# A change to a kernel

A Trainium2 kernel in raw Bass. Each change is traced through the code before it is run; then its result is given, and at the end why.

## The inputs

From the reference program:

~~~python
kernel_name = 'mk_seq_preln_d2_jaxref_r4_7e42b8'
~~~

The reference program's inputs, by name, type and shape:

~~~text
L0_attn_x: float32 [8, 1024, 256]
L0_attn_w_qkv: float32 [256, 768]
L0_attn_w_out: float32 [256, 256]
L0_ffn_proj: float32 [256, 16]
L0_ffn_C1: float32 [16, 128]
L0_ffn_Win1: float32 [257, 128]
L0_ffn_Wout1: float32 [1024, 128]
L0_ffn_C2: float32 [16, 128]
L0_ffn_Win2: float32 [1025, 128]
L0_ffn_Wout2: float32 [256, 128]
L1_attn_Wq_down: float32 [256, 1024]
L1_attn_Wk_down: float32 [256, 1024]
L1_attn_Wv_down: float32 [256, 1024]
L1_attn_Wq_up_c: float32 [64, 8]
L1_attn_Wq_up_e: float32 [64, 8]
L1_attn_Wk_up_c: float32 [64, 8]
L1_attn_Wk_up_e: float32 [64, 8]
L1_attn_Wv_up: float32 [64, 16]
L1_attn_Wc: float32 [256, 256]
L1_ffn_Ws1: float32 [256, 128]
L1_ffn_Ws2: float32 [128, 256]
L1_ffn_W1: float32 [8, 256, 128]
L1_ffn_W2: float32 [8, 128, 256]
L1_ffn_Wr: float32 [256, 8]
~~~

## The kernel

This version passes the check below. Parts that the changes do not touch are left out, as marked.

~~~python
import concourse.bass as bass
from concourse import mybir
from concourse.alu_op_type import AluOpType as ALU
from contextlib import ExitStack
F32 = mybir.dt.float32
BF16 = mybir.dt.bfloat16
ACT = mybir.ActivationFunctionType
AX = mybir.AxisListType
P = 128
BANK = 512
LN_EPS = 1e-5
NEG = -1.0e30
LOWEST = -3.0e38
B, T, D = 8, 1024, 256
H = 16
DH = D // H
TT = T // P
KD = D // P
NC = T // BANK
TPC = TT // NC
L = 64
E0, R, O = 16, 128, 1024
OC = O // P
NE, FE = 8, 128
# ... lines 25 to 45 left out
SETUP_COPIES = (11, 10)
PACK_S, PACK_T = True, True
BANKS = (0, 1, 2, 3, 4, 6, 7)
SETUP_BANKS = 5
# ... lines 50 to 55 stand in the diff
    return max(P * j, BANK * c), BANK * (c + 1)
def key_tiles(c):
    return range(TPC * (c + 1))
def attention_passes():
# ... lines 60 to 75 left out
def normalisation(n, b, c):
    return [([("rstd", n, b, c)], "+xn"), ([("norm", n, b, c, 0)], ""), ([("norm", n, b, c, 1)], ""),
            ([("xt", n, b, c, 0)], ""), ([("xt", n, b, c, 1)], "-xn")]
def projection(b, l, c):
    steps = normalisation(2 * l, b, c)
    for m in range(2):
        for w in range(2):
            steps += [([("qk_", b, l, c, m, w)], "" if m or w else "+scratch"), ([("qk", b, l, c, m, w)], "")]
    old = values_before(b, l, c)
    if old:
        steps.append(("after", ("pv", UNIT[old[0], old[1], NG - 1, old[2]], TT - 1)))
    for tp in range(TPC // 2):
        steps += [([("v_", b, l, c, tp)], ""), ([("v", b, l, c, tp)], "")]
    return steps + [("after", ("p2", b, l, c, 1, 0)), ("after", ("p2", b, l, c, 1, 1)), ([], "-scratch")]
def splits(b, l, c, w):
    steps = []
    for m in range(2):
        steps.append(("after", ("qk", b, l, c, m, w)))
        steps += [([(kind, b, l, c, m, w)], "") for kind in (("rot", "add", "p0") if l else ()) + ("rest", "p1", "p2")]
    return steps
def attended(b, l, c):
    steps = [([("yt", b, l, c, 0)], ""), ([("yt", b, l, c, 1)], "")]
    for tp in range(TPC // 2):
        steps += [([("ao_", b, l, c, tp)], ""), ([("ao", b, l, c, tp)], "")]
# ... lines 100 to 109 stand in the diff
    for tp in range(TPC // 2):
        steps.append(([("fo", b, c, tp)], "-scratch" if tp else ""))
# ... lines 112 to 118 stand in the diff
    before = [("after", ("out", n // NC, n % NC))] if n >= 0 else []
    return before + [([("load", b, c)], ""), ([("stat", b, c)], "")]
TIMES = {
    "most": (0.0, ("DVE", 0.19)), "mx": (0.0, ("POOL", 1.15)),
    "load": (0.0, ("SP", 6.0)), "stat": (0.0, ("DVE", 2.2)), "rstd": (0.0, ("POOL", 1.35)), "norm": (0.0, ("ACT", 0.8)),
    "xt": (0.44, ("ACT", 0.6)), "yt": (0.44, ("ACT", 0.6)), "qk_": (0.86,), "qk": (0.86, ("ACT", 0.9)),
# ... lines 125 to 141 stand in the diff
            for p, width in score_parts(i) for h in range(0, HG, packed(width))]
def packed(width):
    return {P: 4, 2 * P: 2}.get(width, 1) if PACK_S else 1
# ... lines 145 to 150 left out
def windows():
    out = [([], [], loaded(0, 0) + loaded(0, 1) + projection(0, 0, 0)), ([(0, 0, 0)], [], projection(0, 0, 1))]
    for b in range(B):
        more = b + 1 < B
        ahead = loaded(b + 1, 0) + projection(b + 1, 0, 0) if more else []
        second = (loaded(b + 1, 1) + projection(b + 1, 0, 1) if more else []) + [("after", ("fo", b, 1, 1))] + projection(b, 1, 1)
        first = [("after", ("fo", b, 0, 1))] + projection(b, 1, 0)
        if b:
            out.append(([(b, 0, 1)], attended(b, 0, 0) + attended(b - 1, 1, 0) + first_ffn(b, 0) + second_ffn(b - 1, 0), []))
            out.append(([(b - 1, 1, 1)], attended(b, 0, 1) + first_ffn(b, 1), first + ahead))
            out.append(([(b, 1, 0)] + ([(b + 1, 0, 0)] if more else []), attended(b - 1, 1, 1) + second_ffn(b - 1, 1), second))
        else:
            out.append(([(0, 0, 1)], attended(0, 0, 0) + first_ffn(0, 0), ahead + first))
            out.append(([(0, 1, 0), (1, 0, 0)], attended(0, 0, 1) + first_ffn(0, 1), second))
    out.append(([(B - 1, 1, 1)], attended(B - 1, 1, 0) + second_ffn(B - 1, 0), []))
    out.append(([], attended(B - 1, 1, 1) + second_ffn(B - 1, 1), []))
    return out
class Plan:
    def __init__(self):
        self.order, self.at = [], {}
        self.pe, self.busy = 0.0, {"ACT": 0.0, "DVE": 0.0, "POOL": 0.0, "SP": 0.0}
        self.chains, self.ready, self.locks = [[] for _ in range(5)], [0.0] * 5, {}
        self.free, self.used, self.place = [0.0 if b >= SETUP_BANKS else NEVER for b in BANKS], [0] * len(BANKS), {}
        self.ring, self.st, self.stepped, self.steps, self.pvs, self.held = [], [], 0, {}, [], []
        self.parts, self.rows, self.out, self.moving = {}, {}, {}, 0.0
        self.s_unit, self.s_items, self.waiting, self.outputs, self.s_first, self.loads = 0, score_items(0), [], [], {}, {}
        self.done, self.open, self.next_load = {}, [0, 0], 0
    def put(self, item, end):
        self.order.append(item)
        self.at[item] = end
# ... lines 181 to 202 left out
        for item in step[0]:
# ... lines 204 to 218 left out
    def give(self, n):
        items, lock = self.chains[n].pop(0)
        through = self.ready[n]
        start = self.ready[n]
        spent = 0.0
        for item in items:
# ... lines 225 to 246 left out
            if item[0] == "mx":
                self.waiting.append((item[1], time + MARGIN))
# ... lines 249 to 282 left out
    def score(self):
        item = self.s_items.pop(0)
        u, i, h, p = item[1:]
        width = dict(score_parts(i))[p]
# ... lines 287 to 327 left out
        self.steps[u, j] = end
# ... lines 329 to 342 left out
        if any(item not in self.at for item in values):
# ... lines 344 to 383 left out
def program_order():
# ... lines 385 to 402 left out
    while main or todo or any(plan.chains) or plan.held or plan.outputs:
# ... lines 404 to 444 left out
        if plan.waiting:
            choices.append((max(plan.waiting[0][1], plan.ring_time()), RANK['mt'], plan.max_rows, ()))
        if plan.outputs and plan.may_normalise(plan.outputs[0][0]):
            choices.append((max(plan.outputs[0][1], plan.ring_time()), RANK['nm'], plan.normalise, ()))
        for n in range(2, 5):
            if plan.head(n):
                choices.append((plan.chain_time(n), 9, "wait", ()))
        if plan.may_load(plan.next_load):
            choices.append((max(plan.parts[key] for key in needed(plan.next_load)), 9, "wait", ()))
        for n in range(2):
            time = plan.chain_time(n)
            if time is not None and not takes_time(plan.head(n)):
                choices.append((time, 9, "wait", ()))
# ... lines 458 to 510 left out
    for item in ORDER:
        if item[0] in kinds:
# ... lines 513 to 528 left out
for _kind, *_key in ORDER:
# ... lines 530 to 533 left out
    elif _kind == "fo" and _key[2] == TPC // 2 - 1:
        VAR[2, _key[0], _key[1]] = len(VAR)
ENT = ordinals("epow")
MT = ordinals("mt")
MOST = ordinals("most")
KEEP = ordinals("keep")
UP = ordinals("up")
# ... lines 541 to 549 left out
def turned_slot(key):
    return 1 if key[0] == "xt" and key[1] in (0, 2) else 0
def plan_transposed():
    before, kept, readers, last = {}, {}, {}, {}
    for item in ORDER:
        kind = item[0]
        if kind in ("xt", "yt") and item[4] == 0:
            key = item[:4]
            old = last.get(turned_slot(key))
            if old:
                before[key], kept[key] = readers[old], old
# ... lines 561 to 569 stand in the diff
    return before, kept
T_BEFORE, T_KEPT = plan_transposed()
def x_slot(b, c):
    return (NC * b + c) % X_SLOTS
# ... lines 574 to 577 left out
def transformer_kernel(nc, x_d, w_qkv_d, w_out_d, proj_d, c1_d, win1_d, wout1_d, c2_d, win2_d, wout2_d,
                       wqd_d, wkd_d, wvd_d, wquc_d, wque_d, wkuc_d, wkue_d, wvu_d, wc_d,
                       ws1_d, ws2_d, w1_d, w2_d, wr_d, cos_d, sin_d, kidx_d, out_d):
    ctx = ExitStack()
    with ctx:
        def sb(name, shape, dt=F32):
            return ctx.enter_context(nc.sbuf_tensor(name, shape, dt))
# ... lines 585 to 587 left out
        turned = sb("turned", [P, 2, KD, BANK])
        scratch = sb("scratch", [P, 8, BANK])
# ... lines 590 to 606 left out
        shift = sb("shift", [P, 4 * NC, TPC])
        minus = sb("minus", [P, 4 * NC, TPC])
        neg_half = sb("neg_half", [P, TPC])
# ... lines 610 to 624 stand in the diff
        sin = sb("sin", [P, T])
        ident = sb("ident", [P, P])
        ident_b = sb("ident_b", [P, P], BF16)
        mask_b = sb("mask_b", [P, BANK], BF16)
        kidx = sb("kidx", [P, 2, E0])
# ... lines 630 to 638 stand in the diff
        flag = sb("flag", [1, 1])
        flag_i = sb("flag_i", [1, 1], mybir.dt.int32)
# ... lines 641 to 647 stand in the diff
        z2 = scratch[:, 7]
        flat = probs[:].rearrange("p a h t -> p (a h t)")
        down = flat[:, 0:3 * KD * H * L].rearrange("p (w k n) -> p w k n", w=3, k=KD)
        dT = flat[:, 3 * KD * H * L:].rearrange("p (i d) -> p i d", d=D)
        early = scratch[:, 4:8].rearrange("p a n -> p (a n)")
        wo1_s = early[:, 0:O].rearrange("p (o r) -> p o r", r=R)
        wo2_s = early[:, O:O + KD * R].rearrange("p (o r) -> p o r", r=R)
        up = early[:, O + KD * R:O + KD * R + 3 * 2 * DH].rearrange("p (w n) -> p w n", w=3)
# ... lines 656 to 659 left out
        kept_d = nc.dram_tensor("kept", [B, NC, P, KD, BANK], F32)
# ... lines 661 to 701 left out
        a_ready = sem("a_ready")
# ... lines 703 to 710 left out
        dve_chain = sem("dve_chain")
# ... lines 712 to 720 left out
        def written(eng, key):
            b, n = PLACE[key]
            eng.wait_ge(full[b], n + 1)
        def arrived(eng, key):
            written(eng, key)
            return t_bank[PLACE[key][0]]
        def read_out(key):
            return drained[PLACE[key][0]]
        def in_sbuf(eng, key):
            b, n = PLACE[key]
            eng.wait_ge(drained[b], n + 1)
# ... lines 732 to 742 left out
        def _(sp):
# ... lines 744 to 763 left out
            def load_stack(u):
# ... lines 765 to 768 left out
                if u >= NBUF:
                    written(sp, last_transposed(u - NBUF, key_tiles(UNITS[u - NBUF][3])[-1]))
                loaded, i, n = stk_loaded[u % NBUF], u % NBUF, BANK * (c + 1)
                heads = slice(HG * g, HG * (g + 1))
                q = q_d[b][l][heads, :, :, BANK * c:BANK * (c + 1)]
                for r in range(2):
                    rows = slice(ROWS_T * r, ROWS_T * (r + 1))
# ... lines 776 to 781 left out
            def load_max(u):
                in_sbuf(sp, ("mt", u))
                sp.dma_start(stk_q[ROWS_S:ROWS, u % NBUF], mT[:]).then_inc(m_loaded, 16)
            def keep(b, c):
                for kd in range(KD):
                    in_sbuf(sp, ("xt", 3, b, c, kd))
                sp.dma_start(kept_d[b, c], turned[:, turned_slot(("xt", 3))]).then_inc(kept, 16)
            def store_x(b, c):
                in_sbuf(sp, ("down", b, c, 1))
# ... lines 791 to 794 left out
            for w, d in enumerate((wqd_d, wkd_d, wvd_d)):
                sp.dma_start(down[:, w], d.rearrange("(k p) n -> p k n", p=P)).then_inc(fold_loaded, 16)
# ... lines 797 to 800 left out
            for odd in range(2):
                part = up[L * odd:L * (odd + 1), :, DH * odd:DH * (odd + 1)]
                sp.dma_start(part[:, 0, 0:hd], wquc_d).then_inc(fold_loaded, 16)
                sp.dma_start(part[:, 0, hd:DH], wque_d).then_inc(fold_loaded, 16)
                sp.dma_start(part[:, 1, 0:hd], wkuc_d).then_inc(fold_loaded, 16)
                sp.dma_start(part[:, 1, hd:DH], wkue_d).then_inc(fold_loaded, 16)
# ... lines 807 to 820 stand in the diff
            assert len(weights) == WEIGHT_LOADS
            late = [weights]
            def load_weights():
                for dst, src in late[0]:
                    sp.dma_start(dst, src).then_inc(w_loaded, 16)
            for kind, *key in ORDER:
# ... lines 827 to 837 left out
                elif kind == "keep":
                    keep(*key)
# ... lines 840 to 847 left out
            with sp.If(routed > 0):
# ... lines 849 to 851 left out
                for n in range(NC * B):
# ... lines 853 to 855 left out
                    sp.wait_ge(g_add, NE * (n + 1))
# ... lines 857 to 859 left out
        def _(pe):
            def claim(key):
                b, n = PLACE[key]
                if n:
                    pe.wait_ge(drained[b], n)
                return t_bank[b], full[b]
            def tile(key):
                b = PLACE[key][0]
                return t_bank[b], full[b]
            def xT(n, b, c, kd):
                return turned[:, turned_slot(("xt", n)), kd, :]
            def need_xT(n, b, c):
                for kd in range(KD):
                    in_sbuf(pe, ("xt", n, b, c, kd))
# ... lines 874 to 905 left out
            def score(u, i, h, p):
                c, slot = UNITS[u][3], u % NBUF
                width = dict(score_parts(i))[p]
# ... lines 909 to 926 left out
            def scores_t(u, j, h):
# ... lines 928 to 932 left out
                cols, width = slice(a - BANK * c, z - BANK * c), z - a
                for k in range(packed_t(j, c)):
                    ins = pe.matmul(out[:, width * k:width * (k + 1)], stk_k[0:ROWS, slot, h + k, P * j:P * (j + 1)],
                                    stk_q[0:ROWS, slot, h + k, cols], start=True, stop=True)
                ins.then_inc(done, 1)
            def weigh_values(u, j):
# ... lines 939 to 941 left out
                else:
                    in_sbuf(pe, last_transposed(u, j))
                if j == 0 and u:
                    pe.wait_ge(o_drained, u)
                if g == 0 and j % TPC == 0:
                    for tp in range(TPC // 2):
                        in_sbuf(pe, ("v", b, l, j // TPC, tp))
                a, z = query_range(j, c)
                cols, v = slice(a - BANK * c, z - BANK * c), v_slot(b, l, j // TPC)
# ... lines 951 to 954 left out
            def normalise(u):
                out, done = claim(("nm", u))
                pe.wait_ge(o_drained, u + 1)
                for i in range(TPC):
                    ins = pe.transpose(out[:, P * i:P * (i + 1)], oT[:, u % 2, P * i:P * (i + 1)], ident[:])
                ins.then_inc(done, 1)
            def transposed_y(b, l, c, kd):
                in_sbuf(pe, ("nm", LAST_UNIT[b, l, c]))
                pt, done = claim(("yt", b, l, c, kd))
                for i in range(TPC):
                    ins = pe.transpose(pt[:, P * i:P * (i + 1)], y[:, PASS[b, l, c] % 2, i, P * kd:P * (kd + 1)], ident[:])
                ins.then_inc(done, 1)
            def project_y(i, b, l, c, tp):
                key = ("ao", b, l, c, tp)
                if i == 0:
                    for kd in range(KD):
                        in_sbuf(pe, ("yt", b, l, c, kd))
                    claim(key)
                pt, done = tile(key)
                yT = turned[:, turned_slot(("yt", b))]
# ... lines 975 to 1001 stand in the diff
                    claim(key)
                pt, done = tile(key)
                ins = pe.matmul(pt, w[:, kd, :], xT(n, b, c, kd), start=kd == 0, stop=kd == KD - 1)
                if kd == KD - 1:
                    ins.then_inc(done, 1)
            def hidden(b, c, o):
                if o == 0:
                    in_sbuf(pe, ("h1", b, c))
                pt, done = claim(("hid", b, c, o))
                pe.matmul(pt, wout1T[:, P * o:P * (o + 1)], z1, start=True, stop=True).then_inc(done, 1)
            def second_product(b, c, k):
                in_sbuf(pe, ("hid", b, c, k))
                acc, done = claim(("z", b, c)) if k == 0 else tile(("z", b, c))
                pe.matmul(acc, win2[:, k, :], hsb[k % 3], start=k == 0, stop=k == OC - 1)\
                    .then_inc(h_used if k < OC - 1 else done, 1)
            def last_product(b, c, tp):
                in_sbuf(pe, ("z", b, c))
                pt, done = claim(("fo", b, c, tp))
                for i in range(2):
                    ins = by_token(pt, lambda kd: z2, lambda kd: wout2T[:], i, 2 * tp + i, 1)
                ins.then_inc(done, 1)
            def expert_down(b, c, tp):
                in_sbuf(pe, ("up", b, c))
                pt, done = claim(("down", b, c, tp))
                for i in range(2):
                    ins = by_token(pt, lambda kd: hq[:], lambda kd: ws2[:], i, 2 * tp + i, 1)
                ins.then_inc(done, 1)
            def largest_gate():
                pe.wait_ge(gap_ready, NC * B + 1)
                pt, done = claim(("flag",))
                pe.transpose(pt[0:1, 0:P], gtop[:], ident[:]).then_inc(done, 1)
            def fold():
# ... lines 1034 to 1043 left out
                for w in range(3):
# ... lines 1045 to 1061 left out
                    for kd in range(KD):
                        for a in range(2):
                            ins = pe.transpose(pt[:, D * kd + P * a:D * kd + P * (a + 1)], wT[:, a, P * kd:P * (kd + 1)], ident[:])
                    ins.then_inc(w_full, 1)
                for a in range(2):
                    pt = setup_bank()
                    for i in range(4):
                        ins = pe.transpose(pt[:, P * i:P * (i + 1)], wo1_s[:, 4 * a + i, :], ident[:])
                    ins.then_inc(w_full, 1)
                pt = setup_bank()
                for i in range(KD):
                    ins = pe.transpose(pt[:, P * i:P * (i + 1)], wo2_s[:, i, :], ident[:])
# ... lines 1074 to 1078 left out
            for item in ORDER:
                kind, *key = item
                if kind == "xt":
                    transposed_x(*key)
                elif kind in ("qk_", "qk"):
                    project_qk(kind == "qk", *key)
                elif kind in ("v_", "v"):
# ... lines 1086 to 1097 left out
                    normalise(*key)
                elif kind == "yt":
                    transposed_y(*key)
# ... lines 1101 to 1108 stand in the diff
                    gates(*key)
                elif kind in ("h1_", "h1"):
                    wide_product(kind == "h1", ("h1", *key), 1, *key, win1)
                elif kind == "hid":
                    hidden(*key)
                elif kind == "z":
# ... lines 1115 to 1122 stand in the diff
                    expert_down(*key)
                elif kind == "flag":
                    largest_gate()
# ... lines 1126 to 1128 left out
            with pe.If(routed > 0):
                pe.wait_ge(main_done, 3)
                pe.wait_ge(g_loaded, 32)
                for q, (b, c, e) in enumerate(ROUTED):
# ... lines 1133 to 1136 left out
                    for kd in range(KD):
                        ins = pe.matmul(bank[2], g_w1[:, e, kd, :], turned[:, 0, kd, :], start=kd == 0, stop=kd == KD - 1)
# ... lines 1139 to 1142 left out
                    for t in range(TPC):
                        ins = by_token(bank[t // 2], lambda kd: hq[:], lambda kd: g_w2[:, e, :], t % 2, t, 1)
                    ins.then_inc(g_down, 1)
        @block.scalar
        def _(act):
            def copy_turned(item):
                key, kd = item[:4], item[4]
                if kd == 0 and key in T_BEFORE:
                    b, n = PLACE[T_BEFORE[key]]
                    act.wait_ge(full[b], n + 1)
                    if T_KEPT[key][:2] == ("xt", 3):
                        act.wait_ge(kept, 16 * (KEEP["keep", T_KEPT[key][2], T_KEPT[key][3]] + 1))
                pt = arrived(act, item)
                act.activation(turned[:, turned_slot(key), kd, :], pt, ACT.Copy).then_inc(read_out(item), 1)
            normed = []
            def normalised(n, b, c, a):
                i, src = NC * n + c, x[:, x_slot(b, c)]
                if a == 0:
                    act.wait_ge(ln_rstd, LN["rstd", n, b, c] + 1)
                    if normed:
                        bk, k = PLACE["xt", *normed[-1], KD - 1]
# ... lines 1164 to 1169 left out
            def copy_q(item):
# ... lines 1171 to 1177 left out
                pt = arrived(act, item)
                if l == 0:
                    if o >= PRING:
                        parts_in_dram(act, o - PRING)
                    act.activation(parts[:, o % PRING, 0], pt, ACT.Copy).then_inc(part0_ready, 1)
                act.activation(qf[o % QRING], pt, ACT.Copy).then_inc(read_out(item), 1)
            def part0(*key):
# ... lines 1185 to 1188 left out
                act.activation(parts[:, o % PRING, 0], qf[o % QRING], ACT.Copy).then_inc(part0_ready, 1)
            def part1(*key):
                o = PROJ["qk", *key]
                act.wait_ge(rest_ready, REST["rest", *key] + 1)
                act.activation(parts[:, o % PRING, 1], qf[o % QRING], ACT.Copy).then_inc(part1_ready, 1)
            def copy_v(item):
# ... lines 1195 to 1200 left out
                pt = arrived(act, item)
                act.activation(vaug[:, v_slot(b, l, c), 2 * tp:2 * tp + 2, :, 0:DH],
                               pt.rearrange("p (t h d) -> p t h d", t=2, h=H), ACT.Copy).then_inc(read_out(item), 1)
            def exponentials(u, j, h):
# ... lines 1205 to 1208 left out
                cols = slice(a - BANK * c, z - BANK * c)
                k = packed_t(j, c)
                src = arrived(act, ("st", u, j, h))[:, 0:k * (z - a)].rearrange("q (k w) -> q k w", k=k)
                act.activation(probs[:, step % PBUF, h:h + k, cols], src, ACT.Exp, scale=SCALE)\
                    .then_inc(read_out(("st", u, j, h)), 1)
            def copy_o(u):
                act.wait_ge(pv_done, PV["pv", u, key_tiles(UNITS[u][3])[-1]] + 1)
# ... lines 1216 to 1221 stand in the diff
                    act.wait_ge(h_used, (OC - 1) * ENT["epow", b, c] + o - 2)
                act.activation(hsb[o % 3], arrived(act, item), ACT.Gelu).then_inc(read_out(item), 1)
            def fold():
                units = [0]
                def copy(dst, n=BANK):
# ... lines 1227 to 1234 left out
                    act.activation(dst, src, ACT.Copy).then_inc(w_drained[0], 1)
# ... lines 1236 to 1245 left out
            for item in ORDER:
# ... lines 1247 to 1249 left out
                elif kind in ("xt", "yt"):
# ... lines 1251 to 1259 left out
                elif kind == "p1":
                    part1(*key)
                elif kind == "st":
# ... lines 1263 to 1273 stand in the diff
                elif kind == "hid":
                    gelu(item)
                elif kind == "fo":
                    last_fo[0] = item
                elif kind == "gate":
                    act.wait_ge(gap_ready, UP["up", *key] + 1)
                    act.activation(zsm[:, 1, :], zsm[:, 0, :], ACT.Exp).then_inc(egap_ready, 1)
                elif kind == "up":
# ... lines 1282 to 1284 left out
                    pt = arrived(act, item)
# ... lines 1286 to 1297 left out
        def _(pool):
# ... lines 1299 to 1304 left out
            done(pool.memset(ident[:], 0.0))
            done(pool.affine_select(out=ident[:], in_=ident[:], compare_op=ALU.not_equal, fill=1.0, base=0,
# ... lines 1307 to 1317 left out
            def inverse_root(n, b, c):
# ... lines 1319 to 1322 left out
                pool.tensor_tensor(shift[:, i], minus[:, i], rstd[:, i], ALU.mult).then_inc(ln_rstd, 1)
            def times_cos(*key):
# ... lines 1325 to 1332 left out
                pool.tensor_tensor(qc[w], qf[o % QRING], cos[:, cols], ALU.mult).then_inc(cos_ready, 1)
# ... lines 1334 to 1372 left out
            for kind, *key in ORDER:
# ... lines 1374 to 1387 left out
                elif kind == "epow":
                    pool.wait_ge(ent_var, ENT["epow", *key] + 1)
                    pool.tensor_tensor(zsm[:, 2, :], zsm[:, 1, :], neg_half[:], ALU.pow).then_inc(ent_rstd, 1)
                elif kind == "eroot":
                    pool.wait_ge(delta_ready, ENT["epow", *key] + 1)
                    pool.tensor_tensor(zsm[:, 5, :], zsm[:, 4, :], half[:], ALU.pow).then_inc(root_ready, 1)
        @block.vector
        def _(dve):
# ... lines 1396 to 1415 left out
            def swap_pairs(*key):
# ... lines 1417 to 1425 left out
                dve.tensor_tensor(qs[w], qs[w], sin[:, BANK * key[2]:BANK * (key[2] + 1)], ALU.mult).then_inc(sin_ready, 1)
            def maximum(u, i, h, p):
# ... lines 1428 to 1430 left out
                width = dict(score_parts(i))[p]
                k = packed(width)
                tile, most = arrived(dve, item)[:, 0:k * width], mx[:, u % 2, h:h + k, i - TPC * c, p]
                if BANK * p + width == P * (i + 1) and k == 1:
                    dve.tensor_tensor_reduce(tile, tile, mask_b[:, BANK - width:BANK], 1.0, LOWEST, ALU.add, ALU.max, most)\
                        .then_inc(read_out(item), 1)
                else:
                    dve.tensor_reduce(most, tile.rearrange("q (k w) -> q k w", k=k), AX.X, ALU.max)\
                        .then_inc(read_out(item), 1)
            def greater(u):
                in_sbuf(dve, score_items(u)[-1])
                dve.tensor_tensor(mx[:, u % 2, :, :, 1], mx[:, u % 2, :, :, 0], mx[:, u % 2, :, :, 1], ALU.max).then_inc(most_ready, 1)
            def max_rows(u):
                pt = arrived(dve, ("mt", u))
                if MT["mt", u]:
                    dve.wait_ge(m_loaded, 16 * MT["mt", u])
                dve.tensor_copy(mT[:], pt[0:NP * HG, 0:BANK // 2].bitcast(BF16)).then_inc(read_out(("mt", u)), 1)
            def normalise(u):
                b, l, g, c = UNITS[u]
                k = PASS[b, l, c]
                if g == 0 and k >= 2:
                    bk, t = PLACE["yt", *PASSES[k - 2], KD - 1]
                    dve.wait_ge(full[bk], t + 1)
                if u:
                    in_sbuf(dve, ("nm", u - 1))
                src = arrived(dve, ("nm", u)).rearrange("q (t h v) -> q t h v", t=TPC, h=HG)
# ... lines 1457 to 1459 left out
                dve.tensor_tensor(dst, src[:, :, :, 0:DH], w, ALU.mult).then_inc(read_out(("nm", u)), 1)
            def add_to_x(item, b, c, tp):
                pt = arrived(dve, item)
                tiles = x[:, x_slot(b, c), 2 * tp:2 * tp + 2, :]
                dve.tensor_tensor(tiles, pt.rearrange("p (t d) -> p t d", t=2), tiles, ALU.add).then_inc(read_out(item), 1)
            def residual(item, n, b, c, tp):
                add_to_x(item, b, c, tp)
                in_sbuf(dve, item)
                statistics(n, c, x[:, x_slot(b, c)], range(2 * tp, 2 * tp + 2))
            def wide(v):
                return v.rearrange("p (t a) -> p t a", a=1).broadcast_to([P, TPC, E0])
            def every(v):
                return v.rearrange("p (a k) -> p a k", a=1).broadcast_to([P, TPC, E0])
            zs, zq = cum[:, 0, 0:TPC, :], cum[:, 0, TPC:2 * TPC, :]
# ... lines 1474 to 1480 stand in the diff
                in_sbuf(dve, item)
                link(dve.tensor_tensor(zt[:], zc[:], zc[:], ALU.mult))
                link(dve.tensor_reduce(zsm[:, 1, :], zt[:], AX.X, ALU.add))
                dve.tensor_scalar(zsm[:, 1, :], zsm[:, 1, :], 1.0 / E0, LN_EPS, ALU.mult, ALU.add).then_inc(ent_var, 1)
            def entmax(b, c, part):
                n = ENT["epow", b, c]
                if part == 1:
                    dve.wait_ge(ent_rstd, n + 1)
                    link(dve.scalar_tensor_tensor(zc[:], zc[:], 0.5, wide(zsm[:, 2, :]), ALU.mult, ALU.mult))
                    link(dve.tensor_reduce(zsm[:, 0, :], zc[:], AX.X, ALU.max))
                    link(dve.tensor_tensor(zc[:], zc[:], wide(zsm[:, 0, :]), ALU.subtract))
                elif part == 2:
                    for t in range(TPC):
                        ins = dve.max(zs[:, t, 0:8], zc[:, t, :])
                    link(ins)
                    for t in range(TPC):
                        ins = dve.match_replace(zt[:, t, :], zs[:, t, 0:8], zc[:, t, :], LOWEST)
# ... lines 1498 to 1501 left out
                elif part == 3:
                    link(dve.tensor_tensor(zq, zs, zs, ALU.mult))
                    a = cum[:, 0]
                    for r, s in enumerate((1, 2)):
                        z = cum[:, 1 + r % 2]
                        dve.tensor_copy(z[:, :, 0:s], a[:, :, 0:s])
                        link(dve.tensor_tensor(z[:, :, s:E0], a[:, :, s:E0], a[:, :, 0:E0 - s], ALU.add))
                        a = z
                elif part == 4:
                    a = cum[:, 2]
                    for r, s in enumerate((4, 8)):
                        z = cum[:, 1 + r % 2]
                        dve.tensor_copy(z[:, :, 0:s], a[:, :, 0:s])
                        link(dve.tensor_tensor(z[:, :, s:E0], a[:, :, s:E0], a[:, :, 0:E0 - s], ALU.add))
                        a = z
                    inv = kidx[:, 1, :].rearrange("p (a k) -> p a k", a=1).broadcast_to([P, 2 * TPC, E0])
                    link(dve.tensor_tensor(cum[:, 1], a, inv, ALU.mult))
                    link(dve.tensor_tensor(zt[:], mean, mean, ALU.mult))
                    link(dve.tensor_tensor(zt[:], zt[:], square, ALU.subtract))
                    link(dve.tensor_tensor(zt[:], zt[:], one_k, ALU.add))
                elif part == 5:
                    link(dve.tensor_scalar(zt[:], zt[:], 1e-34, None, ALU.max))
                    link(dve.tensor_tensor(zw[:], mean, zs, ALU.subtract))
                    link(dve.scalar_tensor_tensor(zw[:], zw[:], 0.0, zw[:], ALU.max, ALU.mult))
# ... lines 1526 to 1528 left out
                    link(dve.tensor_tensor(zt[:], zw[:], zt[:], ALU.mult))
                    dve.tensor_reduce(zsm[:, 4, :], zt[:], AX.X, ALU.add).then_inc(delta_ready, 1)
                    link(dve.tensor_tensor(zw[:], zw[:], mean, ALU.mult))
                    link(dve.tensor_reduce(zsm[:, 3, :], zw[:], AX.X, ALU.add))
                    link(dve.tensor_tensor(zc[:], zc[:], wide(zsm[:, 3, :]), ALU.subtract))
# ... lines 1534 to 1547 stand in the diff
                    ins = dve.max(zt[:, t, 0:8], zc[:, t, 0:NE])
                link(ins)
                dve.tensor_tensor(zsm[:, 0, :], zt[:, :, 1], zt[:, :, 0], ALU.subtract).then_inc(gap_ready, 1)
            def gates(b, c):
                g = gate[:, b, TPC * c:TPC * (c + 1)]
                dve.wait_ge(egap_ready, UP["up", b, c] + 1)
# ... lines 1554 to 1556 left out
                link(dve.tensor_tensor(g, zc[:, :, 0:NE], zt[:, :, 0:1].broadcast_to([P, TPC, NE]), ALU.is_ge))
                link(dve.tensor_tensor(g, g, zsm[:, 2, :].rearrange("p (t a) -> p t a", a=1).broadcast_to([P, TPC, NE]), ALU.mult))
                n = UP["up", b, c]
# ... lines 1560 to 1562 left out
            def square_relu(item):
                n = UP[item]
                pt = arrived(dve, item)
                dve.wait_ge(relu_ready, n + 1)
                if n:
                    bk, k = PLACE["down", *sorted_up[n - 1], 1]
                    dve.wait_ge(full[bk], k + 1)
                dve.scalar_tensor_tensor(hq[:], pt, 0.0, hr[:], ALU.max, ALU.mult).then_inc(hq_ready, 1)
                dve.wait_ge(hq_ready, n + 1)
                dve.sem_inc(read_out(item), 1)
            sorted_up = [item[1:] for item in UP]
            def any_routed(item):
                pt = arrived(dve, item)
# ... lines 1576 to 1578 left out
                dve.sem_inc(read_out(item), 1)
            def fold():
# ... lines 1581 to 1593 left out
                        copy(dT[:, 2 * a:2 * a + 2, :])
                    copy(wT)
                    copy(wqkv[1][:, :, D * w:D * (w + 1)])
# ... lines 1597 to 1602 stand in the diff
                dve.memset(stk_k[ROWS_A:P, i, :, :], -1.0)
            dve.memset(o_bank, 0.0)
            dve.wait_ge(pool_chain, 8)
            dve.drain().then_inc(ready0, 1)
            for item in ORDER:
# ... lines 1608 to 1627 left out
                elif kind == "fo":
                    residual(item, 2, *key)
                elif kind == "logit":
                    centred_logits(item)
                elif kind == "ent":
                    entmax(*key)
                elif kind == "h1":
# ... lines 1635 to 1638 left out
                elif kind == "route":
# ... lines 1640 to 1642 left out
                elif kind == "up":
# ... lines 1644 to 1651 left out
            with dve.If(routed > 0):
                for q, (b, c, e) in enumerate(ROUTED):
                    dve.wait_ge(g_relu, q + 1)
                    dve.scalar_tensor_tensor(hq[:], bank[2], 0.0, hr[:], ALU.max, ALU.mult).then_inc(g_square, 1)
# ... lines 1656 to 1694 left out
~~~

## The check

Each version is built for the chip and then run in the instruction-level simulator with its race detector on. The run must end, and the outputs must be finite and agree with the reference within bounds. A version can fail by a data race, a semaphore race, a deadlock, NaN or inf, wrong values, a read of memory that it has not written, or a refusal by the build. The simulator fills memory that was never written with NaN and refuses most reads of bytes that still belong to an earlier tile.

## Change 1, to the kernel above

~~~diff
--- before.py
+++ after.py
@@ -50,6 +50,7 @@
 S_MOST, ST_MOST = 4, 3
 MARGIN = 2.0
 HOLD = 0
+STRIP = 32
 def score_parts(i):
     return [(p, min(BANK, P * (i + 1) - BANK * p)) for p in range(NC) if P * (i + 1) > BANK * p]
 def query_range(j, c):
@@ -100,10 +101,10 @@
     return [("after", ("nm", UNIT[b, l, NG - 1, c]))] + steps
 def first_ffn(b, c):
     steps = normalisation(1, b, c)
-    steps += [([("logit_", b, c)], ""), ([("logit", b, c)], ""), ([("epow", b, c)], "")]
+    steps += [([("lg", b, c)], ""), ([("logit", b, c)], ""), ([("epow", b, c)], "")]
     steps += [([("ent", b, c, k)], "") for k in range(1, 6)]
     steps += [([("eroot", b, c)], ""), ([("ent", b, c, 6)], ""), ([("at", b, c)], "+scratch"),
-              ([("g", b, c, 0)], ""), ([("g", b, c, 1)], ""), ([("h1_", b, c)], ""), ([("h1", b, c)], "")]
+              ([("g", b, c, 0), ("g", b, c, 1)], ""), ([("h1_", b, c)], ""), ([("h1", b, c)], "")]
     for o in range(OC + 1):
         steps += [([("hid", b, c, o)], "+gelu" if o == 0 else "")] if o < OC else []
         steps += [([("z", b, c, o - 1)], "-gelu" if o == OC else "")] if o else []
@@ -112,7 +113,7 @@
     return steps
 def second_ffn(b, c):
     return normalisation(3, b, c) + [
-        ([("keep", b, c)], ""), ([("route_", b, c)], ""), ([("route", b, c)], ""), ([("up_", b, c)], ""), ([("up", b, c)], ""),
+        ([("keep", b, c)], ""), ([("rt", b, c)], ""), ([("route", b, c)], ""), ([("up_", b, c)], ""), ([("up", b, c)], ""),
         ([("gate", b, c)], ""), ([("down", b, c, 0)], ""), ([("down", b, c, 1), ("out", b, c)], "")]
 def loaded(b, c):
     n = NC * b + c - X_SLOTS
@@ -125,17 +126,17 @@
     "rot": (0.0, ("DVE", 1.5), ("POOL", 1.0)), "add": (0.0, ("POOL", 1.2)), "p0": (0.0, ("ACT", 0.63)),
     "rest": (0.0, ("POOL", 1.16)), "p1": (0.0, ("ACT", 0.63)), "p2": (0.0, ("POOL", 1.16)),
     "v_": (0.86,), "v": (0.86, ("ACT", 0.6)), "ao_": (0.86,), "ao": (0.86, ("DVE", 1.9)),
-    "logit_": (0.89,), "logit": (0.89, ("DVE", 1.7)), "epow": (0.0, ("POOL", 1.0)), "ent": (0.0, ("DVE", 1.6)),
-    "eroot": (0.0, ("POOL", 1.0)), "at": (0.44, ("ACT", 0.6)), "g": (1.05, ("ACT", 0.6)), "h1_": (0.86,),
+    "lg": (0.55, ("ACT", 0.3)), "logit": (0.11, ("DVE", 1.7)), "epow": (0.0, ("POOL", 1.0)), "ent": (0.0, ("DVE", 1.6)),
+    "eroot": (0.0, ("POOL", 1.0)), "at": (0.44, ("ACT", 0.6)), "g": (0.55, ("ACT", 0.6)), "h1_": (0.86,),
     "h1": (0.86, ("DVE", 0.75)), "hid": (0.86, ("ACT", 0.6)), "z": (0.86,), "fo": (0.86, ("DVE", 1.9)),
-    "keep": (0.0,), "route_": (0.89,), "route": (0.89, ("DVE", 1.1)), "up_": (0.86,), "up": (0.86, ("ACT", 0.6), ("DVE", 0.75)),
+    "keep": (0.0,), "rt": (0.55, ("ACT", 0.3)), "route": (0.11, ("DVE", 1.1)), "up_": (0.86,), "up": (0.86, ("ACT", 0.6), ("DVE", 0.75)),
     "gate": (0.0, ("ACT", 0.3), ("DVE", 1.6)), "down": (0.86, ("DVE", 0.7)), "out": (0.0,),
 }
 OVERLAP = {"ACT": 0.1, "DVE": 0.08, "POOL": 0.0, "SP": 0.0}
 SEEN = 0.06
 HOP = 0.2
 NEVER = 1e9
-TILES = ("xt", "yt", "qk_", "v_", "ao_", "logit_", "at", "g", "h1_", "fo", "route_", "up_", "down")
+TILES = ("xt", "yt", "qk_", "v_", "ao_", "lg", "logit", "at", "g", "h1_", "fo", "rt", "route", "up_", "down")
 def score_items(u):
     b, l, g, c = UNITS[u]
     return [("s", u, i, h, p) for i in reversed(range(TPC * c, TPC * (c + 1)))
@@ -561,9 +562,9 @@
             last[turned_slot(key)] = key
         if kind in ("qk", "v"):
             readers["xt", 2 * item[2], item[1], item[3]] = item
-        elif kind in ("logit", "h1"):
+        elif kind in ("lg", "h1"):
             readers["xt", 1, item[1], item[2]] = item
-        elif kind in ("route", "up"):
+        elif kind in ("rt", "up"):
             readers["xt", 3, item[1], item[2]] = item
         elif kind == "ao":
             readers["yt", item[1], item[2], item[3]] = item
@@ -610,15 +611,15 @@
         half = sb("half", [P, TPC])
         wqkv = [sb(f"wqkv{l}", [P, KD, 3 * D]) for l in range(2)]
         wo = [sb(f"wo{l}", [P, KD, D]) for l in range(2)]
-        projw = sb("projw", [P, KD, E0])
-        c12 = sb("c12", [E0, 2, R])
+        projw = sb("projw", [P, KD, STRIP])
+        c12 = sb("c12", [STRIP + E0, R])
         win1 = sb("win1", [P, KD, R])
         bias1 = sb("bias1", [P, 1])
         wout1T = sb("wout1T", [R, O])
         win2 = sb("win2", [P, OC, R])
         bias2 = sb("bias2", [P, 1])
         wout2T = sb("wout2T", [R, D])
-        wr = sb("wr", [P, KD, NE])
+        wr = sb("wr", [P, KD, STRIP])
         ws1 = sb("ws1", [P, KD, FE])
         ws2 = sb("ws2", [P, D])
         cos = sb("cos", [P, T])
@@ -630,9 +631,10 @@
         zsm = sb("zsm", [P, 6, TPC])
         zc = sb("zc", [P, TPC, E0])
         zt = sb("zt", [P, TPC, E0])
-        zu = sb("zu", [P, TPC, E0])
+        narrow = sb("narrow", [P, P])
         zw = sb("zw", [P, TPC, E0])
         cum = sb("cum", [P, 3, 2 * TPC, E0])
+        zu = cum[:].rearrange("p a t e -> p (a t e)")[:, 0:TPC * (STRIP + E0)].rearrange("p (t e) -> p t e", t=TPC)
         gate = sb("gate", [P, B, TT, NE])
         gmax = sb("gmax", [P, NC * B])
         gtop = sb("gtop", [P, 1])
@@ -641,7 +643,7 @@
         qf = [scratch[:, i] for i in range(QRING)]
         qs = [scratch[:, QRING + i] for i in range(SRING)]
         qc = [scratch[:, QRING + SRING + i] for i in range(SRING)]
-        aT = scratch[0:E0, 0]
+        aT = scratch[0:STRIP + E0, 0]
         gsb = [scratch[:, 1], scratch[:, 2]]
         z1 = scratch[:, 3]
         hsb = [scratch[:, 4 + i] for i in range(3)]
@@ -807,14 +809,14 @@
                 sp.dma_start(part[:, 2], wvu_d).then_inc(fold_loaded, 16)
             weights = [
                 (wo[0][:], w_out_d.rearrange("(k p) n -> p k n", p=P)),
-                (projw[:], proj_d.rearrange("(k p) n -> p k n", p=P)),
-                (c12[:, 0], c1_d), (c12[:, 1], c2_d),
+                (projw[:, :, 0:E0], proj_d.rearrange("(k p) n -> p k n", p=P)),
+                (c12[0:E0], c1_d), (c12[STRIP:STRIP + E0], c2_d),
                 (win1[:], win1_d[0:D, :].rearrange("(k p) r -> p k r", p=P)),
                 (bias1[:], win1_d[D:D + 1, :].rearrange("a r -> r a")),
                 (win2[:], win2_d[0:O, :].rearrange("(o p) r -> p o r", p=P)),
                 (bias2[:], win2_d[O:O + 1, :].rearrange("a r -> r a")),
                 (wo[1][:], wc_d.rearrange("(k p) n -> p k n", p=P)),
-                (wr[:], wr_d.rearrange("(k p) n -> p k n", p=P)),
+                (wr[:, :, 0:NE], wr_d.rearrange("(k p) n -> p k n", p=P)),
                 (ws1[:], ws1_d.rearrange("(k p) f -> p k f", p=P)),
                 (ws2[:], ws2_d), (cos[:], cos_d), (sin[:], sin_d), (kidx[:], kidx_d),
             ]
@@ -975,27 +977,29 @@
                 ins = by_token(pt, lambda kd: yT[:, kd, :], lambda kd: wo[l][:, kd, :], i, 2 * tp + i, KD)
                 if i:
                     ins.then_inc(done, 1)
-            def small_product(a, key, n, b, c, w, width):
-                if a == 0:
-                    need_xT(n, b, c)
-                    claim(key)
-                pt, done = tile(key)
-                for i in range(2 * a, 2 * a + 2):
-                    for kd in range(KD):
-                        ins = pe.matmul(pt[:, width * i:width * (i + 1)], xT(n, b, c, kd)[:, P * i:P * (i + 1)], w[:, kd, :],
+            def narrow_product(key, n, b, c, w):
+                need_xT(n, b, c)
+                pt, done = claim(key)
+                for kd in range(KD):
+                    for t in range(TPC):
+                        ins = pe.matmul(pt[STRIP * t:STRIP * (t + 1), 0:P], w[:, kd, :], xT(n, b, c, kd)[:, P * t:P * (t + 1)],
                                         start=kd == 0, stop=kd == KD - 1)
-                if a:
-                    ins.then_inc(done, 1)
+                ins.then_inc(done, 1)
+            def by_tokens_again(key, source):
+                in_sbuf(pe, source)
+                pt, done = claim(key)
+                pe.transpose(pt[:, 0:P], narrow[:], ident[:]).then_inc(done, 1)
             def transposed_a(b, c):
                 pe.wait_ge(a_ready, ENT["epow", b, c] + 1)
                 pt, done = claim(("at", b, c))
                 for i in range(TPC):
-                    ins = pe.transpose(pt[0:E0, P * i:P * (i + 1)], zu[:, i, :], ident[:])
+                    ins = pe.transpose(pt[0:STRIP + E0, P * i:P * (i + 1)], zu[:, i, :], ident[:])
                 ins.then_inc(done, 1)
             def gates(b, c, n):
                 in_sbuf(pe, ("at", b, c))
                 pt, done = claim(("g", b, c, n))
-                pe.matmul(pt, c12[:, n, :], aT, start=True, stop=True).then_inc(done, 1)
+                strip = slice(STRIP * n, STRIP * n + E0)
+                pe.matmul(pt, c12[strip], aT[strip], start=True, stop=True).then_inc(done, 1)
             def wide_product(kd, key, n, b, c, w):
                 if kd == 0:
                     need_xT(n, b, c)
@@ -1101,8 +1105,10 @@
                 elif kind in ("ao_", "ao"):
                     pe.wait_ge(w_loaded, 16 * WEIGHT_LOADS)
                     project_y(kind == "ao", *key)
-                elif kind in ("logit_", "logit"):
-                    small_product(kind == "logit", ("logit", *key), 1, *key, projw, E0)
+                elif kind == "lg":
+                    narrow_product(item, 1, *key, projw)
+                elif kind == "logit":
+                    by_tokens_again(item, ("lg", *key))
                 elif kind == "at":
                     transposed_a(*key)
                 elif kind == "g":
@@ -1115,8 +1121,10 @@
                     second_product(*key)
                 elif kind == "fo":
                     last_product(*key)
-                elif kind in ("route_", "route"):
-                    small_product(kind == "route", ("route", *key), 3, *key, wr, NE)
+                elif kind == "rt":
+                    narrow_product(item, 3, *key, wr)
+                elif kind == "route":
+                    by_tokens_again(item, ("rt", *key))
                 elif kind in ("up_", "up"):
                     wide_product(kind == "up", ("up", *key), 3, *key, ws1)
                 elif kind == "down":
@@ -1216,6 +1224,12 @@
                 if u >= 2:
                     written(act, ("nm", u - 2))
                 act.activation(oT[:, u % 2], o_bank, ACT.Copy).then_inc(o_drained, 1)
+            last_narrow = []
+            def copy_narrow(item):
+                if last_narrow:
+                    written(act, last_narrow[-1])
+                last_narrow.append(("logit" if item[0] == "lg" else "route", *item[1:]))
+                act.activation(narrow[:], arrived(act, item)[:, 0:P], ACT.Copy).then_inc(read_out(item), 1)
             def gelu(item):
                 b, c, o = item[1:]
                 if o >= 3:
@@ -1263,11 +1277,13 @@
                     exponentials(*key)
                 elif kind == "o":
                     copy_o(*key)
+                elif kind in ("lg", "rt"):
+                    copy_narrow(item)
                 elif kind == "at":
                     done = len([1 for it in ORDER[:ORDER.index(item)] if it[0] == "p2"])
                     act.wait_ge(parts_ready, done)
                     pt = arrived(act, item)
-                    act.activation(aT, pt[0:E0, :], ACT.Copy).then_inc(read_out(item), 1)
+                    act.activation(aT, pt[0:STRIP + E0, :], ACT.Copy).then_inc(read_out(item), 1)
                 elif kind == "g":
                     pt = arrived(act, item)
                     act.activation(gsb[key[2]], pt, ACT.Copy).then_inc(read_out(item), 1)
@@ -1474,7 +1490,7 @@
             mean, square = cum[:, 1, 0:TPC, :], cum[:, 1, TPC:2 * TPC, :]
             one_k, count = every(kidx[:, 1, :]), every(kidx[:, 0, :])
             def centred_logits(item):
-                pt = arrived(dve, item)[:, 0:TPC * E0].rearrange("p (t e) -> p t e", t=TPC)
+                pt = arrived(dve, item)[:, 0:P].rearrange("p (t e) -> p t e", t=TPC)[:, :, 0:E0]
                 link(dve.tensor_reduce(zsm[:, 0, :], pt, AX.X, ALU.add))
                 link(dve.tensor_scalar(zsm[:, 0, :], zsm[:, 0, :], 1.0 / E0, None, ALU.mult))
                 dve.tensor_tensor(zc[:], pt, wide(zsm[:, 0, :]), ALU.subtract).then_inc(read_out(item), 1)
@@ -1534,14 +1550,15 @@
                 else:
                     dve.wait_ge(root_ready, n + 1)
                     link(dve.tensor_tensor(zc[:], zc[:], wide(zsm[:, 5, :]), ALU.add))
-                    dve.scalar_tensor_tensor(zu[:], zc[:], 0.0, zc[:], ALU.max, ALU.mult).then_inc(a_ready, 1)
+                    dve.scalar_tensor_tensor(zu[:, :, 0:E0], zc[:], 0.0, zc[:], ALU.max, ALU.mult)
+                dve.scalar_tensor_tensor(zu[:, :, STRIP:], zc[:], 0.0, zc[:], ALU.max, ALU.mult).then_inc(a_ready, 1)
             def gated(item, bias, gate_item, dst):
                 pt = arrived(dve, item)
                 in_sbuf(dve, gate_item)
                 dve.scalar_tensor_tensor(dst, pt, bias[:, 0:1], gsb[gate_item[3]], ALU.add, ALU.mult).then_inc(read_out(item), 1)
             def router(item):
                 b, c = item[1:]
-                pt = arrived(dve, item)[:, 0:TPC * NE].rearrange("p (t e) -> p t e", t=TPC)
+                pt = arrived(dve, item)[:, 0:P].rearrange("p (t e) -> p t e", t=TPC)[:, :, 0:NE]
                 dve.tensor_copy(zc[:, :, 0:NE], pt).then_inc(read_out(item), 1)
                 in_sbuf(dve, item)
                 for t in range(TPC):
@@ -1597,6 +1614,8 @@
                 for a in range(2):
                     copy(wout1T[:, BANK * a:BANK * (a + 1)])
                 copy(wout2T[:], D)
+            for w in (projw, wr):
+                dve.memset(w[:], 0.0)
             dve.memset(up, 0.0).then_inc(up_zeroed, 1)
             dve.memset(vaug[:], 1.0)
             for i in range(NBUF):
~~~

### Trace

1. Hunks in order.
 - `STRIP = 32` is new.
 - `first_ffn` and `second_ffn`: `logit_`/`route_` become `lg`/`rt`, and the two `g` items join one step.
 - `TIMES` and `TILES` follow the new names, so `logit` and `route` are now PSUM tiles of their own.
 - `plan_transposed`: the last readers of `turned` for norms 1 and 3 become `lg`/`h1` and `rt`/`up`.
 - Buffers: `projw` and `wr` grow to 32 columns, `c12` becomes [48, 128], `narrow` [128, 128] is new, and `zu` becomes a view of `cum`. `aT` has 48 partitions.
 - The DMAs fill parts of `projw`, `c12` and `wr`.
 - PE: `narrow_product` and `by_tokens_again` replace `small_product`; `at` transposes 48 columns; `gates` contracts over a strip.
 - ACT: `copy_narrow` is new, and the `at` copy takes 48 partitions.
 - DVE: logits and router read strided views, `entmax` writes `zu` twice, and two memsets are new.

2. `narrow_product`. For t = 0..3 the output is `pt[32t:32t+32, 0:P]`, with stationary `w[:, kd, :]` of 32 columns and moving 128 columns. Do four groups interleaved over kd in one bank clear each other? Each group occupies its own 32-partition quadrant. The Trainium skill's PSUM page says `first_mm` clears per bank and quadrant, and that groups in different quadrants are independent. These are column tiles, not row tiles, so the second-trip accumulation at kd = 1 is sound. `ins.then_inc(done, 1)` sits on the last matmul, and matmuls complete in order.

3. Padding columns. Columns 16..31 of `projw` and 8..31 of `wr` come from `dve.memset(w[:], 0.0)`. Could the memset overwrite loaded weights? It precedes `dve.memset(up, 0.0).then_inc(up_zeroed, 1)` on DVE. SP's wait on `up_zeroed` and the place where `load_weights` is called lie in left-out lines, so this order cannot be settled from print. Nothing printed contradicts it.

4. `narrow`. ACT writes all [128, 128] from the claimed bank, after `arrived`. PE's `by_tokens_again` waits `in_sbuf(pe, source)` before the transpose. Before overwriting, `copy_narrow` waits `written(act, last_narrow[-1])`, the transpose that read the old contents. The first trip has an empty list and nothing to protect. Columns 32t..32t+15 of the transposed row are tile t's logits, which `rearrange("p (t e) -> p t e", t=TPC)[:, :, 0:E0]` selects. That closes.

5. `gates`. `strip` is 0:16 or 32:48, and `c12[strip]` and `aT[strip]` start on the same quadrant boundary with K = 16. `c12` rows 16..31 are never loaded and never read. The operands are legal.

6. `zu` geometry. `cum` has 3·8·16 = 384 elements per partition, and `zu` takes 4·48 = 192 from element 0. `zs` is elements 0..63, `zq` 64..127, `mean` 128..191. `zu[:, t, 32:48]` is therefore elements 32..47, 80..95, 128..143 and 176..191. Those lie in `zs` tile 2, `zq` tile 1, `mean` tile 0 and `mean` tile 3. If `zu` were written only after the last use of `cum`, the sharing would be harmless. Does the code do so?

7. `entmax` indentation. The chain `if part == 1:` ... `else:` stands at 16 spaces. The line writing `zu[:, :, 0:E0]` is at 20, inside `else`. The line `dve.scalar_tensor_tensor(zu[:, :, STRIP:], ...).then_inc(a_ready, 1)` is at 16, level with `else:`. It therefore runs after every branch. `first_ffn` issues `("ent", b, c, k)` for k = 1..5 and then 6, so the write and the increment occur six times per (b, c), not once.

8. First (b, c), n = 0.
 - Part 1 ends with a linked subtract on `zc`, then the extra instruction writes the four strips and raises `a_ready` to 1.
 - Part 2 fills `zs` by `dve.max(zs[:, t, 0:8], ...)` with no wait on the extra write. Both touch elements 32..39.
 - Part 2's own extra write then puts max(zc,0)·zc over elements 32..47, the sorted values of tile 2.
 - Part 3's first instruction, `dve.tensor_tensor(zq, zs, zs, ALU.mult)`, reads `zs`. The extra write increments only `a_ready`, on which no printed DVE line waits, and carries no `link`. The VectorE page warns that its DRAIN does not make a same-engine read-after-write safe without a semaphore. The long runs of `link` follow that rule, and this pair lacks it.
 - After part 4 the extra overwrites `mean` in tiles 0 and 3, and part 5 reads `mean` in `tensor_tensor(zw[:], mean, zs, ALU.subtract)`.
 Other DVE items may fall between parts, and a wait within them could order a given pair by chance, so one pair may escape.

9. Cross-engine side. `transposed_a` waits `pe.wait_ge(a_ready, ENT["epow", b, c] + 1)`. For n = 0 the threshold 1 is met by part 1. For n = 1 the threshold 2 was met by part 2 of the first pass, and by the last pass, n = 15, the threshold 16 falls to the third pass's increments. So the wait no longer covers part 6. Is there another barrier before PE reads `zu[:, i, :]`? `claim(("at", b, c))` waits for an old bank's drain, not for `ent` 6, and the `ORDER` position fixes only each engine's own queue. PE's transpose reads all 48 columns, while DVE in parts 2..6 writes those same bytes. No printed edge orders the two, so this is a race on SBUF. Should PE run early on the first pass, it could also read elements not yet written.

10. Is `a_ready` itself a semaphore race? All its increments come from DVE in queue order, so each threshold is met by a definite increment, only the wrong one. The fault shows in the data.

11. Later passes. Would the next `entmax` overwrite `zu` before PE has read it, even with one write? DVE's `h1` waits for `g`, which follows `at`, and these steps precede the next pass in the chain. That part closes.

12. Weighing. The extra write runs in parts 1..5 on every schedule. It leaves `zu` unprotected against PE and collides with unlinked DVE uses of `cum`. The race detector should meet this first. Wrong gates from the clobbered `zs` and `mean` would follow if the detector passed it; a read of unwritten bytes depends on timing. The forecast is a data race.

Verdict before the run: it fails with a data race (chance of passing: 3 in 100).

### Result

The version failed with a data race.

~~~text
RaceCondition: Single-core race (core 0)
READ(cum) without proper synchronization with prior op WRITE(cum) which is DVE instruction #274, but this READ is only synchronized with DVE instructions through #273.
Prior Instruction I-42394 : DVE TensorScalarPtr wait:S[dve_chain]>=23 out=[dt.float32@cum_set+32:[[384, 128], [48, 4], [1, 16]]] in=[dt.float32@zc_set:[[64, 128], [1, 64]], 0, dt.float32@zc_set:[[64, 128], [1, 64]]] op0=AluOpType.max reverse0=False op1=AluOpType.mult reverse1=False apply_transpose=False is_tensor_scalar_addr=False is_scalar_tensor_tensor=True is_tensor_tensor_scan=False negate_second_output=False  update:S[a_ready]++1
Current Instruction I-42403 : DVE TensorTensor out=[dt.float32@cum_set+64:[[384, 128], [1, 64]]] in=[dt.float32@cum_set:[[384, 128], [1, 64]], dt.float32@cum_set:[[384, 128], [1, 64]]] op=AluOpType.mult  update:S[dve_chain]++1
~~~

## Trying a fix

Steps 7 and 8 found this: DVE #274 is part 2's stray `zu[:, :, STRIP:]` write (`cum+32`, `a_ready++`); I-42403 is part 3's `zq` product, synchronized only through #273. The write and its increment must belong to part 6 alone, so its indentation is the repair.

~~~diff
--- before.py
+++ after.py
@@ -1552,5 +1552,5 @@
                     link(dve.tensor_tensor(zc[:], zc[:], wide(zsm[:, 5, :]), ALU.add))
                     dve.scalar_tensor_tensor(zu[:, :, 0:E0], zc[:], 0.0, zc[:], ALU.max, ALU.mult)
-                dve.scalar_tensor_tensor(zu[:, :, STRIP:], zc[:], 0.0, zc[:], ALU.max, ALU.mult).then_inc(a_ready, 1)
+                    dve.scalar_tensor_tensor(zu[:, :, STRIP:], zc[:], 0.0, zc[:], ALU.max, ALU.mult).then_inc(a_ready, 1)
             def gated(item, bias, gate_item, dst):
                 pt = arrived(dve, item)
~~~

`zu` is then written only in part 6, after the linked uses of `cum`, and `a_ready` rises once per pass, matching `ENT + 1`. The increment on the second write also covers the first, earlier in the same queue. The unused columns 16..31 of `zu` hold values written in parts 2 to 4. Remaining risk: the order of the `projw` and `wr` memsets against their loads rests on left-out lines, and the first fault may hide another. Chance of passing: 90 in 100.

The patched version passed the check.

The run confirms that the order is complete on the paths that it executed in the simulator; the patched version was not run on a chip. The patch cures the fault: the five early writes and increments are gone, and the 48-column transpose, the strips and the view of `cum` all stay. It gives up nothing of the change, and no other printed place has the slip. That #274 belongs to part 2 is likely; the message does not name the part.

## Why change 1 failed

The rule by which the check refuses the version is the one step 8 takes from the VectorE page: queue order and the DRAIN alone do not make a same-engine read-after-write safe. Before the change `zu` was a buffer apart from `cum`, written only under `else`, with `a_ready` raised once per pass.

A chip would be harmed even with perfect order: part 1 subtracts the row maximum, so `zc` is at most 0, the strip is zeros, and tile 2's sorted values are wiped before part 3.

The trace in hindsight. The forecast was right. Step 7 decided it, by reading the indentation; step 6 gave the overlapping elements and step 8 named the pair that the message reports. Recounted, these hold: the view takes 4·48 = 192 of 384 elements, and six increments a pass put threshold 16 in the third pass (13 to 18).

Step 9's early release of PE is a second fault that the message does not reach; the patched version lacks it, since only the last part raises `a_ready`. Step 3 rested on left-out lines, and step 11 on a chain order that is not fully printed. The patched version keeps both places and passes, so in the simulator those doubts close.

To carry over. When a change adds a write or an increment in or after an if/elif chain, check by indentation in which branches it runs. If the written buffer is a view of a work buffer, list which live slices the write overlaps; if the write raises a semaphore, check that the increment count still matches the waiter's threshold.
